# A change to a kernel

A Trainium2 kernel in raw Bass. Each change is traced through the code before it is run; then its result is given, and at the end why.

## The inputs

The reference program's inputs, by name, type and shape:

~~~text
x: float32 [8, 96, 64, 64]
L0_conv_in_proj_w: float32 [384, 96]
L0_conv_conv_w: float32 [192, 1, 4]
L0_conv_conv_b: float32 [192]
L0_conv_x_proj_w: float32 [38, 192]
L0_conv_dt_proj_w: float32 [192, 6]
L0_conv_dt_proj_b: float32 [192]
L0_conv_A_log: float32 [192, 16]
L0_conv_D: float32 [192]
L0_conv_out_proj_w: float32 [96, 192]
L0_conv_ln_gamma: float32 [96]
L0_conv_ln_beta: float32 [96]
L1_attn_Wqkv: float32 [96, 288]
L1_attn_bqkv: float32 [288]
L1_attn_Wff: float32 [96, 96]
L1_attn_bff: float32 [96]
L1_ffn_W1: float32 [384, 96]
L1_ffn_b1: float32 [384]
L1_ffn_W2: float32 [96, 384]
L1_ffn_b2: float32 [96]
~~~

## The kernel

This version passes the check below. Parts that the changes do not touch are left out, as marked.

~~~python
import numpy as np
import concourse.bass as bass
from concourse import mybir
from contextlib import ExitStack
B, C, L = 8, 96, 4096
INNER, STATE, TAPS, RANK = 192, 16, 4, 6
HEADS, HIDDEN = 6, 384
T = 512
CH = L // T
HALO = TAPS - 1
QUADS = C // 32
HALVES = INNER // C
SUB = 8
KS = 32 // SUB
BLOCKS = INNER // SUB
TRIPLES = BLOCKS // QUADS
HBLK = BLOCKS // HALVES
NDBU = 3
# ... lines 19 to 24 stand in the diff
def build(nc, I, out):
    f32, f32r, f16 = mybir.dt.float32, mybir.dt.float32r, mybir.dt.float16
    fp8 = mybir.dt.float8e5
# ... lines 28 to 31 left out
    with ctx:
        def sb(name, shape, dt=f32):
            return ctx.enter_context(nc.sbuf_tensor(name, shape, dt))
# ... lines 35 to 38 left out
        class Progress:
            def __init__(self, name, per=1):
                self.sem, self.per = sem(name), per
            def at(self, k, n=None):
                return k * self.per + (LEAD * self.per + (self.per if n is None else n))
# ... lines 44 to 52 left out
        wz = sb("wz", [C, INNER])
        wcv = sb("wcv", [C, TAPS, INNER])
        cb = sb("cb", [C, HALVES])
        dsk = sb("dsk", [C, HALVES])
        dtb = sb("dtb", [C, HALVES])
        wx = sb("wx", [C, HALVES, 128])
        dtw1 = sb("dtw1", [128, INNER], f32r)
        dtw2 = sb("dtw2", [128, INNER], f32r)
        selB = sb("selB", [128, 128], f32r)
        selC = sb("selC", [128, 128], f32r)
# ... lines 63 to 68 stand in the diff
        avg = sb("avg", [C, C])
        grp = sb("grp", [C, 2, C])
        ident = sb("ident", [C, C])
        mask = sb("mask", [C, C])
        gam = sb("gam", [C, 1])
        bet = sb("bet", [C, 1])
# ... lines 75 to 94 left out
        un = sb("un", [C, HALO + T])
        raw = sb("raw", [C, 4, T])
        xz = sb("xz", [C, 2, 4, T])
        st = sb("st", [128, T], f32r)
        Bb = sb("Bb", [128, 2, T])
        Cb = sb("Cb", [128, 2, T])
        xb = sb("xb", [C, HALVES, T])
        sp = sb("sp", [C, HALVES, T])
        dl, du = xb, sp
        rr = sb("rr", [C, 4, HALVES, T], f32r)
# ... lines 105 to 107 left out
        yv = sb("yv", [C, HALVES, T])
        xq = sb("xq", [C, T])
        sq = sb("sq", [C, T])
        rs = sb("rs", [C, T])
        tq = sb("tq", [C, T])
# ... lines 113 to 118 left out
        x1 = sb("x1", [C, T])
        x1s = nc.dram_tensor("x1s", (C, L), f32).ap()
        th = sb("th", [C + 1, CH, T])
        q8 = sb("q8", [C, T], fp8)
# ... lines 123 to 129 stand in the diff
        DU = [bank("DU0"), bank("DU1")]
        w_in = sem("w_in")
        w_clear = sem("w_clear")
# ... lines 133 to 141 left out
        o_out, x1_out, x1_in = sem("o_out"), sem("x1_out"), sem("x1_in")
        normed = Progress("normed")
        gset = Progress("gset")
        front_mm = Progress("front_mm", 4)
        front_ev = Progress("front_ev", 4)
        silued = Progress("silued")
        back_mm = Progress("back_mm", 5)
        back_ev = Progress("back_ev", 5)
        rest_st = Progress("rest_st")
        clamped = Progress("clamped")
        sp_exp, sp_ln = Progress("sp_exp"), Progress("sp_ln")
        delta_done, du_done = Progress("delta_done"), Progress("du_done")
        round_done = Progress("round_done", 2)
        rest_done = Progress("rest_done", 2)
        da_bc, du_bc = Progress("da_bc", BLOCKS), Progress("du_bc", BLOCKS)
        exp_done = Progress("exp_done", BLOCKS)
        tt_done = Progress("tt_done", BLOCKS)
        scanned = Progress("scanned", BLOCKS)
# ... lines 160 to 169 stand in the diff
        f_apply, f_x2, f_cen, f_sq, f_var = (Progress(n) for n in ("f_apply", "f_x2", "f_cen", "f_sq", "f_var"))
        f_ln, f_rs, f_q8 = (Progress(n) for n in ("f_ln", "f_rs", "f_q8"))
        f_up, f_h16, f_hb, f_h8 = Progress("f_up", 3), Progress("f_h16", 3), Progress("f_hb", 3), Progress("f_h8")
# ... lines 173 to 182 stand in the diff
        block = ctx.enter_context(nc.Block())
        def own_wait(eng):
            eng.sem_inc(passed, 1)
# ... lines 186 to 210 left out
        def _(sp_eng):
# ... lines 212 to 242 left out
            def batch(b, more):
# ... lines 244 to 255 left out
                sp_eng.wait_ge(hc_done.sem, hc_done.at(b * CH + CH - 1))
                sp_eng.dma_start(x2, x1s.rearrange("c (k t) -> c k t", t=T)).then_inc(x1_in, 16)
                for c in range(CH):
                    k = b * CH + c
                    sp_eng.wait_ge(f_out.sem, f_out.at(k))
                    sp_eng.dma_start(out[b, :, c * T:(c + 1) * T], yo[:, :]).then_inc(o_out, 16)
            batches(sp_eng, batch)
            sp_eng.wait_ge(o_out, 16 * (B * CH + 1))
        @block.gpsimd
        def _(pool):
            nc.gpsimd.memset(wx[:, :, :], 0.0).then_inc(w_clear, 1)
# ... lines 267 to 278 stand in the diff
                    pool.wait_ge(back_ev.sem, back_ev.at(g, 5))
                if j % QUADS == 0:
# ... lines 281 to 294 stand in the diff
            credit(nc.scalar, by_act)
            act.wait_ge(w_in, WEIGHTS_IN)
# ... lines 297 to 301 left out
            nc.scalar.activation(gt[:, 0, :], QA[0:C, 0:B], ACT.Square).then_inc(g_sq, 1)
            act.wait_ge(g_var, 1)
            act.wait_ge(w_ready, 1)
            nc.scalar.activation(gt[:, 2, :], QB[0:C, 0:B], ACT.Ln, bias=epsn[0:C, :]).then_inc(g_ln, 1)
            act.wait_ge(g_ln, 1)
            nc.scalar.activation(gsc[:, :], gt[:, 2, :], ACT.Exp, scale=-0.5).then_inc(g_scale, 1)
# ... lines 308 to 310 left out
            def set_batch(b):
                nc.scalar.copy(cgs[:, 0:1], gsc[:, bass.ds(b, 1)])
                nc.scalar.copy(cgs[:, 1:2], gsh[:, bass.ds(b, 1)]).then_inc(gset.sem, 1)
                act.wait_ge(gset.sem, gset.at(b))
            def norm(k, c, count):
                act.wait_ge(x_in, 16 * (count + 1))
                lo = HALO if c == 0 else 0
                if lo:
                    act.wait_ge(front_mm.sem, front_mm.at(k - 1))
                    nc.scalar.copy(un[:, 0:HALO], zero[0:C, 0:HALO])
                nc.scalar.activation(un[:, lo:], un[:, lo:], ACT.Identity, bias=cgs[:, 1:2],
# ... lines 322 to 333 stand in the diff
                act.wait_ge(gated.sem, gated.at(k - 2))
                nc.scalar.activation(xz[:, p, :, :], raw[:, :, :], ACT.Silu).then_inc(silued.sem, 1)
                nc.scalar.preload_act_table_set(EXP_LN)
            def round_bcd(k):
                act.wait_ge(back_mm.sem, back_mm.at(k, 1))
                act.wait_ge(back_mm.sem, back_mm.at(k - 1))
                nc.scalar.copy(st[:, :], P[:, :]).then_inc(back_ev.sem, 1)
# ... lines 341 to 347 stand in the diff
                if n == 0:
# ... lines 349 to 365 stand in the diff
                                     scale=A[:, j:j + 1]).then_inc(exp_done.sem, 1)
            def inv_std(k, n):
                act.wait_ge(post_mm.sem, post_mm.at(k, 2 + 2 * n))
                act.wait_ge(post_dve.sem, post_dve.at(k, 1) if n else post_dve.at(k - 1, 3))
                nc.scalar.activation(rs[:, :], QB[0:C, :], ACT.Ln, bias=epsn[0:C, :]).then_inc(post_ln.sem, 1)
                act.wait_ge(post_ln.sem, post_ln.at(k, n + 1))
                nc.scalar.activation(rs[:, :], rs[:, :], ACT.Exp, scale=-0.5).then_inc(post_act.sem, 1)
            def square(k, n):
# ... lines 374 to 383 stand in the diff
                nc.scalar.copy(tT[:, :, 0:C], QB[:, 0:4 * C].rearrange("p (a c) -> p a c", c=C))\
                    .then_inc(post_act.sem, 1)
            set_batch(0)
            norm(0, 0, 0)
            for n in range(4):
                front_evac(0, n)
            silu(0, 0)
            norm(1, 1, 1)
            round_bcd(0)
            dt_evac(0, 0)
            dt_evac(0, 1)
# ... lines 395 to 452 stand in the diff
                for s in range(CH + 4):
                    if 0 <= s - 1 < CH:
# ... lines 455 to 458 left out
                    if 0 <= s - 2 < CH:
# ... lines 460 to 462 left out
                        nc.scalar.activation(rs[:, :], DU[0][0:C, :], ACT.Ln, bias=epsn[0:C, :]).then_inc(f_ln.sem, 1)
                        act.wait_ge(f_ln.sem, f_ln.at(k))
                        nc.scalar.activation(rs[:, :], rs[:, :], ACT.Exp, scale=-0.5).then_inc(f_rs.sem, 1)
                    if 0 <= s - 3 < CH:
                        k = b * CH + s - 3
                        for m, bk in enumerate((DU[1], QA, QB)):
# ... lines 469 to 471 left out
                            nc.scalar.copy(h16[:, m, :], bk[:, :]).then_inc(f_h16.sem, 1)
                    if 0 <= s - 4 < CH:
# ... lines 474 to 476 left out
                        nc.scalar.copy(y16[:, :], P[0:C, :]).then_inc(f_y16.sem, 1)
            batches(act, batch)
        @block.vector
        def _(dve):
            steps = [0]
            def step(ins):
                steps[0] += 1
                ins.then_inc(w_dve, 1)
# ... lines 485 to 490 stand in the diff
            nc.vector.sem_inc(o_out, 16)
            for b in range(B):
                src = gx[b % 2]
                dve.wait_ge(gx_in[b % 2], 16 * (b // 2 + 1))
                for c in range(CH):
                    step(nc.vector.bn_stats(bst[:, c, :], src[:, c, :]))
                nc.vector.bn_aggr(mv[:, b, :], bst[:, :, :]).then_inc(gx_used, 1)
                dve.wait_ge(gx_used, b + 1)
            nc.vector.tensor_copy(gt[:, 3, :], mv[:, :, 0]).then_inc(g_mean, 1)
            dve.wait_ge(w_in, WEIGHTS_IN)
# ... lines 501 to 506 stand in the diff
            step(nc.vector.tensor_copy(dtw1[:, :], dtw))
            step(nc.vector.tensor_tensor(dtw2[:, :], dtw, dtw1[:, :], ALU.subtract))
            step(nc.vector.tensor_copy(selB[:, :], cst[:, 0:128]))
            step(nc.vector.tensor_copy(selC[:, :], cst[:, 128:256]))
            step(nc.vector.tensor_copy(selK[:, :, :], cst[:, 256:768].rearrange("p (k m) -> p k m", m=128)))
            step(nc.vector.tensor_scalar(w1q[:, :], w1f, 1.0, None, ALU.mult, saturate=False))
            step(nc.vector.tensor_scalar(w2q[:, :, :], w2f, 1.0, None, ALU.mult, saturate=False))
            step(nc.vector.tensor_scalar(b1h[:, :], b1f[:, :], 1.0, None, ALU.mult, saturate=False))
            step(nc.vector.tensor_scalar(b2h[:, :], b2f[:, :], 1.0, None, ALU.mult, saturate=False))
            step(nc.vector.tensor_copy(b1q[:, :], b1h[:, :]))
            nc.vector.tensor_copy(b2q[:, :], b2h[:, :]).then_inc(w_ready, 1)
            dve.wait_ge(g_sq, 1)
            nc.vector.tensor_tensor(gt[:, 1, :], gt[:, 0, :], mv[:, :, 1], ALU.add).then_inc(g_sum, 1)
            dve.wait_ge(g_scale, 1)
            nc.vector.scalar_tensor_tensor(out=gsh[:, :], in0=QA[0:C, B:2 * B], scalar=-1.0, in1=gsc[:, :],
# ... lines 522 to 541 stand in the diff
            def input_term(g, j, p):
                dve.wait_ge(scanned.sem, scanned.at(g, j + 1 - NDBU))
                dve.wait_ge(du_bc.sem, du_bc.at(g, j + 1))
                if j == 0:
                    dve.wait_ge(back_ev.sem, back_ev.at(g, 4))
                nc.vector.tensor_tensor(dbu[:, j % NDBU, :], DU[j % 2][:, :], Bb[:, p, :], ALU.mult)\
                    .then_inc(tt_done.sem, 1)
            def scan(g, j):
                dve.wait_ge(exp_done.sem, exp_done.at(g, j + 1))
                dve.wait_ge(tt_done.sem, tt_done.at(g, j + 1))
                dve.wait_ge(hc_done.sem, hc_done.at(g - 1, j + 1))
# ... lines 553 to 579 stand in the diff
                dve.wait_ge(post_dve.sem, post_dve.at(k - 1))
                if c == 0:
                    nc.vector.tensor_copy(G[:, :], QB[0:C + 1, 0:C + 1]).then_inc(post_dve.sem, 1)
                else:
# ... lines 584 to 590 stand in the diff
                dve.wait_ge(f_out.sem, f_out.at(b * CH - 1))
                dve.wait_ge(hc_done.sem, hc_done.at(b * CH - 1))
                nc.vector.memset(h[:, :, T - 1], 0.0).then_inc(h_zero.sem, 1)
# ... lines 594 to 600 stand in the diff
                        if j + 1 < BLOCKS:
                            input_term(g, j + 1, c % 2)
                        elif c + 1 < CH:
# ... lines 604 to 635 stand in the diff
                dve.wait_ge(fold_mm.sem, fold_mm.at(b, 1))
                nc.vector.tensor_copy(ga[:, :], QA[0:C + 1, 0:C]).then_inc(fold_ev.sem, 1)
                dve.wait_ge(fold_mm.sem, fold_mm.at(b, 2))
                nc.vector.tensor_tensor(gk[:, :], QB[0:C, 0:C], mask[:, :], ALU.mult).then_inc(fold_ev.sem, 1)
                dve.wait_ge(fold_mm.sem, fold_mm.at(b, 3))
                nc.vector.tensor_copy(gp[:, :], QA[0:C, 0:C]).then_inc(fold_ev.sem, 1)
                dve.wait_ge(fold_mm.sem, fold_mm.at(b, 4))
                nc.vector.tensor_copy(MT[:, :], QB[0:C + 1, 0:C]).then_inc(fold_ev.sem, 1)
                dve.wait_ge(x1_in, (b + 1) * 16)
                for s in range(CH + 5):
# ... lines 646 to 669 left out
                    if 0 <= s - 4 < CH:
# ... lines 671 to 675 left out
                        nc.vector.tensor_tensor(yo[:, :], y16[:, :], x2[:, s - 4, :], ALU.add).then_inc(f_out.sem, 1)
            batches(dve, batch)
        @block.tensor
        def _(pe):
            mm = nc.tensor.matmul
            credit(nc.tensor, by_pe)
            def one(o, left, right):
                return mm(o, left, right, start=True, stop=True)
            pe.wait_ge(g_mean, 1)
            pe.wait_ge(w_in, WEIGHTS_IN)
            one(QA[0:C, 0:B], grp[:, 1, :], gt[:, 3, :])
            one(QA[0:C, B:2 * B], grp[:, 0, :], gt[:, 3, :]).then_inc(g_dist, 1)
            pe.wait_ge(g_sum, 1)
            one(QB[0:C, 0:B], grp[:, 0, :], gt[:, 1, :]).then_inc(g_var, 1)
            pe.wait_ge(w_ready, 1)
            pe.wait_ge(g_shift, 1)
# ... lines 692 to 730 stand in the diff
                    pe.wait_ge(sk_in[c % 2], sk_value(g, c))
                    if c == 0:
                        pe.wait_ge(f_rs.sem, f_rs.at(g - 1))
                        pe.wait_ge(f_h16.sem, f_h16.at(g - 1))
                pe.wait_ge(tt_done.sem, tt_done.at(g, j - 1))
                one(DU[j % 2][:, :], selK[64:128, kk, :], sk[64:128, c % 2, half * QUADS + q, :])\
                    .then_inc(du_bc.sem, 1)
            def spread_delta(g, j, c):
                half, q, kk = block_of(j)
# ... lines 740 to 743 left out
                pe.wait_ge(scanned.sem, scanned.at(g, j - 1))
                one(DA[j % 2][:, :], selK[0:64, kk, :], sk[0:64, c % 2, half * QUADS + q, :])\
                    .then_inc(da_bc.sem, 1)
            def sk_value(g, c):
                return (g - c) * (STACK_IN // 2) + (c // 2 + 1) * STACK_IN
            def sum_states(g, t, c):
# ... lines 750 to 776 stand in the diff
                one(QA[0:C, :], cen[:, :], x1[:, :]).then_inc(post_mm.sem, 1)
            def to_tokens(k, c):
                pe.wait_ge(post_dve.sem, post_dve.at(k, 3))
                for a in range(T // 128):
                    last = nc.tensor.transpose(QB[:, a * C:(a + 1) * C], th[0:C, c, a * 128:(a + 1) * 128],
# ... lines 782 to 788 stand in the diff
            def front_all(k):
                z_proj(k, 0)
                z_proj(k, 1)
                for v in range(HALVES):
# ... lines 793 to 809 stand in the diff
                        if j + 1 < BLOCKS:
                            spread_du(g, j + 1, c)
# ... lines 812 to 851 stand in the diff
                to_tokens(k, c)
                gram(k)
                pe.wait_ge(post_dve.sem, post_dve.at(k))
                one(QA[0:C + 1, 0:C], G[:, :], wkv[:, 0:C]).then_inc(fold_mm.sem, 1)
                pe.wait_ge(fold_ev.sem, fold_ev.at(b, 1))
                one(QB[0:C, 0:C], wkv[:, C:2 * C], ga[:, :]).then_inc(fold_mm.sem, 1)
                pe.wait_ge(fold_ev.sem, fold_ev.at(b, 2))
                one(QA[0:C, 0:C], gk[:, :], wff[:, :]).then_inc(fold_mm.sem, 1)
                pe.wait_ge(fold_ev.sem, fold_ev.at(b, 3))
                one(QB[0:C + 1, 0:C], wqT[:, :], gp[:, :]).then_inc(fold_mm.sem, 1)
# ... lines 862 to 868 stand in the diff
                    if s < CH:
                        k = b * CH + s
                        pe.wait_ge(f_x2.sem, f_x2.at(k - 1))
                        one(Y[0:C, :], MT[:, :], th[:, s, :]).then_inc(f_apply.sem, 1)
                    if 0 <= s - 1 < CH:
# ... lines 874 to 876 left out
                        one(DA[(s - 1) % 2][0:C, :], cen[:, :], x2[:, s - 1, :]).then_inc(f_cen.sem, 1)
                    if 0 <= s - 2 < CH:
# ... lines 879 to 881 left out
                        one(DU[0][0:C, :], avg[:, :], sq[:, :]).then_inc(f_var.sem, 1)
# ... lines 883 to 889 left out
                    if 0 <= s - 4 < CH:
# ... lines 891 to 894 left out
                        for m in range(3):
                            last = mm(P[0:C, :], w2q[:, m, :], h8[:, m, :], start=(m == 0), stop=(m == 2))
# ... lines 897 to 952 left out
~~~

## The check

Each version is built for the chip and then run in the instruction-level simulator with its race detector on. The run must end, and the outputs must be finite and agree with the reference within bounds. A version can fail by a data race, a semaphore race, a deadlock, NaN or inf, wrong values, a read of memory that it has not written, or a refusal by the build. The simulator fills memory that was never written with NaN and refuses most reads of bytes that still belong to an earlier tile. The race detector takes semaphore waits and drains, with what follows from them, as order. Queue order serves between TensorE's matmuls and transposes, except in the row-tile case below; on another engine it does not order a compute instruction's write after an earlier compute instruction's read, whatever the distance. It also counts as data races, when nothing orders them, two engines on one PSUM bank and 32-partition quadrant, reads included; two matmuls from different row tiles of one tiling mode into one bank and quadrant; and two Pool instructions in which different Q7 cores both read or both write the same 16 partitions, the cores being counted from each operand's start partition. A wait on an engine's compute instruction covers its earlier compute instructions. Most reads of SBUF or PSUM bytes last written under another tensor's name are refused, padding included.

## Change 1, to the kernel above

~~~diff
--- before.py
+++ after.py
@@ -19,6 +19,11 @@
 NHC = 6
 CLAMP = 20.0
 LEAD = 2
+PE_AT = dict(sums=6, sum6=0, sum7=3, skip0=9, skip1=20, out0=1, out1=7, var0=11, cen=16, var1=19,
+             tr=0, gram=2, xp0=8, xp1=9, dt0=12, dt1=13, z0=6, z1=9, bb=14, cc=15, c0=16, c1=20)
+ACT_AT = dict(silu=6, bcd=9, dt0=12, dt1=13, soft=15, bb=14, cc=16, part0=18, part1=19, norm=4, z0=7, z1=9,
+              c0=20, c1=0, sq0=8, rs0=11, sq1=17, rs1=20, copy=1)
+DVE_AT = dict(gate0=15, gate1=4, bcd=10, clamp=14, delta=16, du=17, rest0=18, rest1=19, t=12, x1=13, th=20, gram=3)
 def block_of(j):
     half, i = divmod(j, HBLK)
     return half, i % QUADS, i // QUADS
@@ -63,6 +68,8 @@
         selK = sb("selK", [128, KS, 128], f32r)
         sumsel = sb("sumsel", [128, KS, 32])
         A = sb("A", [128, BLOCKS])
+        wd = sb("wd", [C, HALVES, C])
+        rounded = sb("rounded", [128, 1])
         wo = sb("wo", [C, HALVES, C])
         wom = sb("wom", [C, HALVES])
         cen = sb("cen", [C, C])
@@ -123,7 +130,7 @@
         h16 = sb("h16", [128, 3, T], f16)
         h8 = sb("h8", [128, 3, T], fp8)
         y16 = sb("y16", [C, T], f16)
-        yo = sb("yo", [C, T])
+        yo = tq
         x2 = h[0:C, 0:CH, :]
         Y, P, QA, QB = bank("Y"), bank("P"), bank("QA"), bank("QB")
         DA = [bank("DA0"), bank("DA1")]
@@ -160,10 +167,9 @@
         hc_done = Progress("hc_done", BLOCKS)
         summed = Progress("summed", TRIPLES)
         h_zero = Progress("h_zero")
-        y_ev = Progress("y_ev", 2)
-        gated = Progress("gated")
+        gated = Progress("gated", 2)
         post_mm = Progress("post_mm", 6)
-        post_act = Progress("post_act", 6)
+        post_act = Progress("post_act", 5)
         post_ln = Progress("post_ln", 2)
         post_dve = Progress("post_dve", 4)
         fold_mm, fold_ev = Progress("fold_mm", 4), Progress("fold_ev", 4)
@@ -173,10 +179,10 @@
         f_down, f_y16, f_yb, f_out = (Progress(n) for n in ("f_down", "f_y16", "f_yb", "f_out"))
         by_act = [normed, gset, front_ev, silued, back_ev, sp_exp, sp_ln, round_done, exp_done, post_act,
                   post_ln, f_sq, f_ln, f_rs, f_h16, f_y16]
-        by_dve = [rest_st, delta_done, du_done, rest_done, tt_done, scanned, h_zero, y_ev, gated, post_dve,
+        by_dve = [rest_st, delta_done, du_done, rest_done, tt_done, scanned, h_zero, gated, post_dve, clamped,
                   f_x2, f_q8, f_hb, f_h8, f_yb, f_out, fold_ev]
         by_pe = [front_mm, back_mm, da_bc, du_bc, summed, post_mm, fold_mm, f_apply, f_cen, f_var, f_up, f_down]
-        by_pool = [clamped, hc_done]
+        by_pool = [hc_done]
         def credit(eng, sems):
             for s in sems:
                 eng.sem_inc(s.sem, LEAD * s.per)
@@ -267,12 +273,6 @@
             nc.gpsimd.memset(dtw, 0.0).then_inc(w_clear, 1)
             nc.gpsimd.memset(tT[:, :, :], 1.0).then_inc(w_clear, 1)
             credit(nc.gpsimd, by_pool)
-            def clamp(k):
-                pool.wait_ge(back_ev.sem, back_ev.at(k, 3))
-                pool.wait_ge(rest_done.sem, rest_done.at(k - 1))
-                pool.wait_ge(round_done.sem, round_done.at(k - 1))
-                own_wait(nc.gpsimd)
-                nc.gpsimd.tensor_scalar(sp[:, :, :], xb[:, :, :], CLAMP, None, ALU.min).then_inc(clamped.sem, 1)
             def product(g, j, p):
                 pool.wait_ge(scanned.sem, scanned.at(g, j + 1))
                 if j == 0:
@@ -281,14 +281,11 @@
                     pool.wait_ge(summed.sem, summed.at(g, j // QUADS - NHC // QUADS + 1))
                 nc.gpsimd.tensor_tensor(hc[:, j % NHC, :], h[:, j, :], Cb[:, p, :], ALU.mult)\
                     .then_inc(hc_done.sem, 1)
-            clamp(0)
             def batch(b, more):
                 for c in range(CH):
                     g = b * CH + c
                     for j in range(BLOCKS):
                         product(g, j, c % 2)
-                        if j == 10 and (c + 1 < CH or more):
-                            clamp(g + 1)
             batches(pool, batch)
         @block.scalar
         def _(act):
@@ -322,12 +319,13 @@
                                      scale=cgs[:, 0:1]).then_inc(normed.sem, 1)
             def front_evac(k, n):
                 act.wait_ge(front_mm.sem, front_mm.at(k, n + 1))
+                src = (QB if n < 2 else P)[0:C, :]
                 if n == 0:
                     act.wait_ge(silued.sem, silued.at(k - 1))
                 if n < 2:
-                    nc.scalar.copy(raw[:, 2 + n, :], P[0:C, :]).then_inc(front_ev.sem, 1)
+                    nc.scalar.copy(raw[:, 2 + n, :], src).then_inc(front_ev.sem, 1)
                 else:
-                    nc.scalar.activation(raw[:, n - 2, :], P[0:C, :], ACT.Identity,
+                    nc.scalar.activation(raw[:, n - 2, :], src, ACT.Identity,
                                          bias=cb[:, n - 2:n - 1]).then_inc(front_ev.sem, 1)
             def silu(k, p):
                 act.wait_ge(front_ev.sem, front_ev.at(k))
@@ -341,7 +339,7 @@
             def dt_evac(k, half):
                 act.wait_ge(back_mm.sem, back_mm.at(k, 2 + half))
                 act.wait_ge(rest_done.sem, rest_done.at(k - 1))
-                nc.scalar.activation(xb[:, half, :], P[0:C, :], ACT.Identity,
+                nc.scalar.activation(xb[:, half, :], (P, QB)[half][0:C, :], ACT.Identity,
                                      bias=dtb[:, half:half + 1]).then_inc(back_ev.sem, 1)
             def bc_evac(k, n, p):
                 act.wait_ge(back_mm.sem, back_mm.at(k, 4 + n))
@@ -349,17 +347,16 @@
                     act.wait_ge(tt_done.sem, tt_done.at(k - 2))
                 else:
                     act.wait_ge(hc_done.sem, hc_done.at(k - 2))
-                nc.scalar.copy((Bb, Cb)[n][:, p, :], P[:, :]).then_inc(back_ev.sem, 1)
+                nc.scalar.copy((Bb, Cb)[n][:, p, :], (P, QB)[n][:, :]).then_inc(back_ev.sem, 1)
             def softplus(k):
                 act.wait_ge(clamped.sem, clamped.at(k))
                 nc.scalar.activation(sp[:, :, :], sp[:, :, :], ACT.Exp).then_inc(sp_exp.sem, 1)
                 act.wait_ge(sp_exp.sem, sp_exp.at(k))
                 nc.scalar.activation(sp[:, :, :], sp[:, :, :], ACT.Ln, bias=1.0).then_inc(sp_ln.sem, 1)
-            def round_parts(k):
-                act.wait_ge(delta_done.sem, delta_done.at(k))
-                nc.scalar.copy(rr[:, 0, :, :], dl[:, :, :]).then_inc(round_done.sem, 1)
-                act.wait_ge(du_done.sem, du_done.at(k))
-                nc.scalar.copy(rr[:, 2, :, :], du[:, :, :]).then_inc(round_done.sem, 1)
+            def round_part(k, n):
+                (done, src) = ((delta_done, dl), (du_done, du))[n]
+                act.wait_ge(done.sem, done.at(k))
+                nc.scalar.copy(rr[:, 2 * n, :, :], src[:, :, :]).then_inc(round_done.sem, 1)
             def exp_block(g, j):
                 act.wait_ge(da_bc.sem, da_bc.at(g, j + 1))
                 nc.scalar.activation(DA[j % 2][:, :], DA[j % 2][:, :], ACT.Exp,
@@ -374,10 +371,6 @@
                 act.wait_ge(post_mm.sem, post_mm.at(k, 1 + 2 * n))
                 act.wait_ge(post_mm.sem, post_mm.at(k, 2) if n else post_mm.at(k - 1, 4))
                 nc.scalar.activation(sq[:, :], QA[0:C, :], ACT.Square).then_inc(post_act.sem, 1)
-            def affine(k):
-                act.wait_ge(post_dve.sem, post_dve.at(k, 1))
-                nc.scalar.activation(tq[:, :], tq[:, :], ACT.Identity, bias=bet[:, :],
-                                     scale=gam[:, :]).then_inc(post_act.sem, 1)
             def token_copy(k):
                 act.wait_ge(post_mm.sem, post_mm.at(k, 5))
                 act.wait_ge(post_mm.sem, post_mm.at(k - 1, 6))
@@ -395,58 +388,67 @@
             bc_evac(0, 0, 0)
             bc_evac(0, 1, 0)
             softplus(0)
-            round_parts(0)
+            round_part(0, 0)
+            round_part(0, 1)
             for n in range(4):
                 front_evac(1, n)
             def batch(b, more):
                 for c in range(CH):
                     g = b * CH + c
-                    back, front, post = c + 1 < CH or more, c + 2 < CH or more, c > 0
+                    back, front = c + 1 < CH or more, c + 2 < CH or more
+                    post, post2 = c > 0, c > 1
                     p = (c + 1) % 2
                     for j in range(BLOCKS):
                         exp_block(g, j)
+                        if post2 and j == ACT_AT["copy"]:
+                            token_copy(g - 2)
+                        if post and j == ACT_AT["sq0"]:
+                            square(g - 1, 0)
+                        if post and j == ACT_AT["rs0"]:
+                            inv_std(g - 1, 0)
+                        if post and j == ACT_AT["sq1"]:
+                            square(g - 1, 1)
+                        if post and j == ACT_AT["rs1"]:
+                            inv_std(g - 1, 1)
                         if back:
-                            if j == 5:
+                            if j == ACT_AT["c1"] and c > 0:
+                                front_evac(g + 1, 3)
+                            if j == ACT_AT["silu"]:
                                 silu(g + 1, p)
-                            if j == 7:
+                            if j == ACT_AT["bcd"]:
                                 round_bcd(g + 1)
-                            if j in (10, 11):
-                                dt_evac(g + 1, j - 10)
-                            if j in (13, 14):
-                                bc_evac(g + 1, j - 13, p)
-                            if j == 12:
+                            if j == ACT_AT["dt0"]:
+                                dt_evac(g + 1, 0)
+                            if j == ACT_AT["dt1"]:
+                                dt_evac(g + 1, 1)
+                            if j == ACT_AT["soft"]:
                                 softplus(g + 1)
-                            if j == 16:
+                            if j == ACT_AT["bb"]:
+                                bc_evac(g + 1, 0, p)
+                            if j == ACT_AT["cc"]:
+                                bc_evac(g + 1, 1, p)
+                            if j == ACT_AT["part0"]:
                                 act.wait_ge(sk_in[c % 2], (b * (CH // 2) + (c // 2 + 1)) * STACK_IN)
-                                round_parts(g + 1)
+                                round_part(g + 1, 0)
+                            if j == ACT_AT["part1"]:
+                                round_part(g + 1, 1)
                         if front:
-                            if j == 6:
+                            if j == ACT_AT["norm"]:
                                 if c + 2 == CH:
                                     set_batch(b + 1)
                                 norm(g + 2, (c + 2) % CH, g + 2)
-                            if j in (11, 12):
-                                front_evac(g + 2, j - 11)
-                            if j == 19:
+                            if j == ACT_AT["z0"]:
+                                front_evac(g + 2, 0)
+                            if j == ACT_AT["z1"]:
+                                front_evac(g + 2, 1)
+                            if j == ACT_AT["c0"]:
                                 front_evac(g + 2, 2)
-                            if j == 23:
-                                front_evac(g + 2, 3)
-                        if post:
-                            if j == 8:
-                                square(g - 1, 0)
-                            if j == 11:
-                                inv_std(g - 1, 0)
-                            if j == 14:
-                                affine(g - 1)
-                            if j == 17:
-                                square(g - 1, 1)
-                            if j == 19:
-                                inv_std(g - 1, 1)
-                            if j == 22:
-                                token_copy(g - 1)
                 k = b * CH + CH - 1
+                token_copy(k - 1)
+                if more:
+                    front_evac(k + 2, 3)
                 square(k, 0)
                 inv_std(k, 0)
-                affine(k)
                 square(k, 1)
                 inv_std(k, 1)
                 token_copy(k)
@@ -485,6 +487,8 @@
                 dve.wait_ge(w_dve, steps[0])
             step(nc.vector.memset(epsn[:, :], 1e-5))
             step(nc.vector.memset(zero[:, :], 0.0))
+            for q in range(4):
+                step(nc.vector.memset(rounded[32 * q:32 * q + 32, :], -float(q % 2)))
             step(nc.vector.memset(th[C:C + 1, :, :], 1.0))
             credit(nc.vector, by_dve)
             nc.vector.sem_inc(x1_out, 16)
@@ -501,6 +505,8 @@
             for t in range(TAPS):
                 step(nc.vector.tensor_tensor(wcv[:, t, :], wxm, cwb[:, t, :], ALU.mult))
             step(nc.vector.reduce_sum(wom[:, :], wo[:, :, :], AX.X))
+            for v in range(HALVES):
+                step(nc.vector.tensor_scalar(wd[:, v, :], ident[:, :], dsk[:, v:v + 1], None, ALU.mult))
             step(nc.vector.tensor_scalar(wom[:, :], wom[:, :], 1.0 / C, None, ALU.mult))
             for v in range(HALVES):
                 step(nc.vector.tensor_scalar(wo[:, v, :], wo[:, v, :], wom[:, v:v + 1], None, ALU.subtract))
@@ -522,20 +528,24 @@
                                            op0=ALU.mult, op1=ALU.mult).then_inc(g_shift, 1)
             def rest_bcd(k):
                 dve.wait_ge(back_ev.sem, back_ev.at(k, 1))
-                for q in (32, 96):
-                    last = nc.vector.tensor_tensor(st[q:q + 32, :], P[q:q + 32, :], st[q:q + 32, :], ALU.subtract)
-                last.then_inc(rest_st.sem, 1)
-            def delta(k, p):
+                nc.vector.scalar_tensor_tensor(out=st[:, :], in0=st[:, :], scalar=rounded[:, :], in1=P[:, :],
+                                               op0=ALU.mult, op1=ALU.add).then_inc(rest_st.sem, 1)
+            def clamp(k):
+                dve.wait_ge(back_ev.sem, back_ev.at(k, 3))
+                dve.wait_ge(rest_done.sem, rest_done.at(k - 1))
+                dve.wait_ge(round_done.sem, round_done.at(k - 1))
+                nc.vector.tensor_scalar(sp[:, :, :], xb[:, :, :], CLAMP, None, ALU.min).then_inc(clamped.sem, 1)
+            def delta(k):
                 dve.wait_ge(sp_ln.sem, sp_ln.at(k))
                 dve.wait_ge(rest_done.sem, rest_done.at(k - 1))
                 dve.wait_ge(round_done.sem, round_done.at(k - 1))
                 nc.vector.tensor_tensor(dl[:, :, :], xb[:, :, :], sp[:, :, :], ALU.max).then_inc(delta_done.sem, 1)
+            def delta_u(k, p):
                 dve.wait_ge(delta_done.sem, delta_done.at(k))
                 dve.wait_ge(silued.sem, silued.at(k))
                 nc.vector.tensor_tensor(du[:, :, :], dl[:, :, :], xz[:, p, 0:2, :], ALU.mult).then_inc(du_done.sem, 1)
             def rest(k, n):
                 dve.wait_ge(round_done.sem, round_done.at(k, n + 1))
-                dve.wait_ge(du_done.sem, du_done.at(k))
                 src = (dl, du)[n]
                 nc.vector.tensor_tensor(rr[:, 2 * n + 1, :, :], src[:, :, :], rr[:, 2 * n, :, :], ALU.subtract)\
                     .then_inc(rest_done.sem, 1)
@@ -553,27 +563,28 @@
                 dve.wait_ge(scanned.sem, scanned.at(g - 1, j + 1))
                 nc.vector.tensor_tensor_scan(h[:, j, :], DA[j % 2][:, :], dbu[:, j % NDBU, :], h[:, j, T - 1:T],
                                              ALU.mult, ALU.add).then_inc(scanned.sem, 1)
-            def skip(k, half, p):
+            def gate(k, half, p):
                 dve.wait_ge(summed.sem, summed.at(k, TRIPLES // 2 * (half + 1)))
                 if half == 0:
                     dve.wait_ge(post_mm.sem, post_mm.at(k - 1, 1))
-                nc.vector.scalar_tensor_tensor(out=yv[:, half, :], in0=xz[:, p, half, :], scalar=dsk[:, half:half + 1],
-                                               in1=Y[0:C, :], op0=ALU.mult, op1=ALU.add).then_inc(y_ev.sem, 1)
-            def gate(k, p):
-                dve.wait_ge(y_ev.sem, y_ev.at(k))
-                nc.vector.tensor_tensor(yv[:, :, :], yv[:, :, :], xz[:, p, 2:4, :], ALU.mult).then_inc(gated.sem, 1)
-            def scale_out(k):
+                nc.vector.tensor_tensor(yv[:, half, :], Y[0:C, :], xz[:, p, 2 + half, :], ALU.mult)\
+                    .then_inc(gated.sem, 1)
+            def scale_out(k, c):
                 dve.wait_ge(post_act.sem, post_act.at(k, 2))
                 dve.wait_ge(post_dve.sem, post_dve.at(k - 1, 2))
-                nc.vector.tensor_tensor(tq[:, :], QA[0:C, :], rs[:, :], ALU.mult).then_inc(post_dve.sem, 1)
+                if c == 0:
+                    dve.wait_ge(o_out, (k + 1) * 16)
+                nc.vector.scalar_tensor_tensor(out=tq[:, :], in0=QA[0:C, :], scalar=gam[:, :], in1=rs[:, :],
+                                               op0=ALU.mult, op1=ALU.mult).then_inc(post_dve.sem, 1)
             def add_x(k, c):
-                dve.wait_ge(post_act.sem, post_act.at(k, 3))
+                dve.wait_ge(post_dve.sem, post_dve.at(k, 1))
                 dve.wait_ge(xq_in, (k + 1) * 16)
                 dve.wait_ge(x1_out, (k + 1) * 16)
                 dve.wait_ge(post_mm.sem, post_mm.at(k - 1, 3))
-                nc.vector.tensor_tensor(x1[:, :], tq[:, :], xq[:, :], ALU.add).then_inc(post_dve.sem, 1)
+                nc.vector.scalar_tensor_tensor(out=x1[:, :], in0=tq[:, :], scalar=bet[:, :], in1=xq[:, :],
+                                               op0=ALU.add, op1=ALU.add).then_inc(post_dve.sem, 1)
             def token_norm(k, c):
-                dve.wait_ge(post_act.sem, post_act.at(k, 5))
+                dve.wait_ge(post_act.sem, post_act.at(k, 4))
                 nc.vector.tensor_tensor(th[0:C, c, :], QA[0:C, :], rs[:, :], ALU.mult).then_inc(post_dve.sem, 1)
             def gram(k, c):
                 dve.wait_ge(post_mm.sem, post_mm.at(k, 6))
@@ -584,7 +595,9 @@
                     nc.vector.tensor_tensor(G[:, :], QB[0:C + 1, 0:C + 1], G[:, :], ALU.add)\
                         .then_inc(post_dve.sem, 1)
             rest_bcd(0)
-            delta(0, 0)
+            clamp(0)
+            delta(0)
+            delta_u(0, 0)
             rest(0, 0)
             rest(0, 1)
             def batch(b, more):
@@ -594,7 +607,7 @@
                 dve.wait_ge(h_zero.sem, h_zero.at(b))
                 for c in range(CH):
                     g = b * CH + c
-                    back, post = c + 1 < CH or more, c > 0
+                    back, post, post2 = c + 1 < CH or more, c > 0, c > 1
                     if c == 0:
                         input_term(g, 0, 0)
                     for j in range(BLOCKS):
@@ -604,32 +617,35 @@
                             input_term(g + 1, 0, (c + 1) % 2)
                         scan(g, j)
                         if post:
-                            if j == 3:
-                                skip(g - 1, 1, (c - 1) % 2)
-                                gate(g - 1, (c - 1) % 2)
-                            if j == 11:
-                                scale_out(g - 1)
-                            if j == 14:
+                            if j == DVE_AT["gram"] and post2:
+                                gram(g - 2, c - 2)
+                            if j == DVE_AT["gate1"]:
+                                gate(g - 1, 1, (c - 1) % 2)
+                            if j == DVE_AT["t"]:
+                                scale_out(g - 1, c - 1)
+                            if j == DVE_AT["x1"]:
                                 add_x(g - 1, c - 1)
-                            if j == 20:
+                            if j == DVE_AT["th"]:
                                 token_norm(g - 1, c - 1)
-                            if j == 23:
-                                gram(g - 1, c - 1)
                         if back:
-                            if j == 7:
+                            if j == DVE_AT["bcd"]:
                                 rest_bcd(g + 1)
-                            if j == 14:
-                                delta(g + 1, (c + 1) % 2)
-                            if j == 16:
+                            if j == DVE_AT["clamp"]:
+                                clamp(g + 1)
+                            if j == DVE_AT["delta"]:
+                                delta(g + 1)
+                            if j == DVE_AT["du"]:
+                                delta_u(g + 1, (c + 1) % 2)
+                            if j == DVE_AT["rest0"]:
                                 rest(g + 1, 0)
-                            if j == 17:
+                            if j == DVE_AT["rest1"]:
                                 rest(g + 1, 1)
-                        if j == 18:
-                            skip(g, 0, c % 2)
+                        if j == DVE_AT["gate0"]:
+                            gate(g, 0, c % 2)
                 k, c = b * CH + CH - 1, CH - 1
-                skip(k, 1, c % 2)
-                gate(k, c % 2)
-                scale_out(k)
+                gram(k - 1, c - 1)
+                gate(k, 1, c % 2)
+                scale_out(k, c)
                 add_x(k, c)
                 token_norm(k, c)
                 gram(k, c)
@@ -692,39 +708,36 @@
             def z_proj(k, n):
                 if n == 0:
                     pe.wait_ge(normed.sem, normed.at(k))
-                    pe.wait_ge(back_ev.sem, back_ev.at(k - 1, 3))
+                    pe.wait_ge(back_ev.sem, back_ev.at(k - 2))
                 else:
                     pe.wait_ge(front_ev.sem, front_ev.at(k, 1))
-                one(P[0:C, :], wz[:, n * C:(n + 1) * C], un[:, HALO:]).then_inc(front_mm.sem, 1)
+                one(QB[0:C, :], wz[:, n * C:(n + 1) * C], un[:, HALO:]).then_inc(front_mm.sem, 1)
             def conv(k, v, t):
                 if t == 0:
                     if v == 0:
-                        pe.wait_ge(front_ev.sem, front_ev.at(k, 2))
-                        pe.wait_ge(back_ev.sem, back_ev.at(k - 1))
+                        pe.wait_ge(back_ev.sem, back_ev.at(k - 1, 4))
                     else:
                         pe.wait_ge(front_ev.sem, front_ev.at(k, 3))
                 last = mm(P[0:C, :], wcv[:, t, v * C:(v + 1) * C], un[:, t:t + T], start=(t == 0), stop=(t == TAPS - 1))
                 if t == TAPS - 1:
                     last.then_inc(front_mm.sem, 1)
-            def x_proj(k, c, p):
-                pe.wait_ge(silued.sem, silued.at(k))
-                if c == 1:
-                    pe.wait_ge(f_y16.sem, f_y16.at(k - 2))
-                for v in range(HALVES):
-                    last = mm(P[:, :], wx[:, v, :], xz[:, p, v, :], start=(v == 0), stop=(v == HALVES - 1))
-                last.then_inc(back_mm.sem, 1)
+            def x_proj(k, c, p, v):
+                if v == 0:
+                    pe.wait_ge(silued.sem, silued.at(k))
+                    if c == 1:
+                        pe.wait_ge(f_y16.sem, f_y16.at(k - 2))
+                last = mm(P[:, :], wx[:, v, :], xz[:, p, v, :], start=(v == 0), stop=(v == HALVES - 1))
+                if v == HALVES - 1:
+                    last.then_inc(back_mm.sem, 1)
             def dt_proj(k, v):
                 if v == 0:
                     pe.wait_ge(rest_st.sem, rest_st.at(k))
-                else:
-                    pe.wait_ge(back_ev.sem, back_ev.at(k, 2))
-                mm(P[0:C, :], dtw1[:, v * C:(v + 1) * C], st[:, :], start=True, stop=False)
-                mm(P[0:C, :], dtw2[:, v * C:(v + 1) * C], st[:, :], start=False, stop=True).then_inc(back_mm.sem, 1)
-            def spread_bc(k, n, z_before):
-                if n == 0 and z_before:
-                    pe.wait_ge(front_ev.sem, front_ev.at(k + 1, 2))
-                pe.wait_ge(back_ev.sem, back_ev.at(k, 3 + n))
-                one(P[:, :], (selB, selC)[n][:, :], st[:, :]).then_inc(back_mm.sem, 1)
+                o = (P, QB)[v][0:C, :]
+                mm(o, dtw1[:, v * C:(v + 1) * C], st[:, :], start=True, stop=False)
+                mm(o, dtw2[:, v * C:(v + 1) * C], st[:, :], start=False, stop=True).then_inc(back_mm.sem, 1)
+            def spread_bc(k, n):
+                pe.wait_ge(back_ev.sem, back_ev.at(k, 2 + n))
+                one((P, QB)[n][:, :], (selB, selC)[n][:, :], st[:, :]).then_inc(back_mm.sem, 1)
             def spread_du(g, j, c):
                 half, q, kk = block_of(j)
                 if j == 0:
@@ -750,27 +763,28 @@
                 kk = t % KS
                 pe.wait_ge(hc_done.sem, hc_done.at(g, QUADS * (t + 1)))
                 if t == 0:
-                    pe.wait_ge(y_ev.sem, y_ev.at(g - 1))
+                    pe.wait_ge(gated.sem, gated.at(g - 1))
                     if c == 0:
                         pe.wait_ge(f_x2.sem, f_x2.at(g - 1))
                 if t == KS:
-                    pe.wait_ge(y_ev.sem, y_ev.at(g, 1))
+                    pe.wait_ge(gated.sem, gated.at(g, 1))
                 for q in range(QUADS):
                     last = mm(Y[32 * q:32 * q + 32, :], sumsel[:, kk, :], hc[:, (QUADS * t + q) % NHC, :],
                               start=(kk == 0), stop=(kk == KS - 1))
                 last.then_inc(summed.sem, 1)
-            def out_proj(k, c):
-                pe.wait_ge(gated.sem, gated.at(k))
-                pe.wait_ge(post_dve.sem, post_dve.at(k - 1, 3))
-                if c == 0:
-                    pe.wait_ge(f_h16.sem, f_h16.at(k - 1))
-                for v in range(HALVES):
-                    last = mm(QA[0:C, :], wo[:, v, :], yv[:, v, :], start=(v == 0), stop=(v == HALVES - 1))
-                last.then_inc(post_mm.sem, 1)
+            def add_skip(p, v):
+                mm(Y[0:C, :], wd[:, v, :], xz[:, p, v, :], start=False, stop=False)
+            def out_proj(k, c, v):
+                pe.wait_ge(gated.sem, gated.at(k, v + 1))
+                if v == 0:
+                    pe.wait_ge(post_dve.sem, post_dve.at(k - 1, 3))
+                    if c == 0:
+                        pe.wait_ge(f_h16.sem, f_h16.at(k - 1))
+                last = mm(QA[0:C, :], wo[:, v, :], yv[:, v, :], start=(v == 0), stop=(v == HALVES - 1))
+                if v == HALVES - 1:
+                    last.then_inc(post_mm.sem, 1)
             def variance(k, n):
-                pe.wait_ge(post_act.sem, post_act.at(k, 4 if n else 1))
-                if n == 0:
-                    pe.wait_ge(post_dve.sem, post_dve.at(k - 1))
+                pe.wait_ge(post_act.sem, post_act.at(k, 3 if n else 1))
                 one(QB[0:C, :], avg[:, :], sq[:, :]).then_inc(post_mm.sem, 1)
             def centre(k, c):
                 pe.wait_ge(post_dve.sem, post_dve.at(k, 2))
@@ -782,7 +796,7 @@
                                                ident[:, :])
                 last.then_inc(post_mm.sem, 1)
             def gram(k):
-                pe.wait_ge(post_act.sem, post_act.at(k, 6))
+                pe.wait_ge(post_act.sem, post_act.at(k, 5))
                 for a in range(T // 128):
                     last = mm(QB[0:C + 1, 0:C + 1], tT[:, a, :], tT[:, a, :], start=(a == 0), stop=(a == T // 128 - 1))
                 last.then_inc(post_mm.sem, 1)
@@ -793,17 +807,19 @@
                     for t in range(TAPS):
                         conv(k, v, t)
             front_all(0)
-            x_proj(0, 0, 0)
+            x_proj(0, 0, 0, 0)
+            x_proj(0, 0, 0, 1)
             dt_proj(0, 0)
             dt_proj(0, 1)
-            spread_bc(0, 0, False)
-            spread_bc(0, 1, False)
+            spread_bc(0, 0)
+            spread_bc(0, 1)
             pe.wait_ge(back_ev.sem, back_ev.at(0))
             front_all(1)
             def batch(b, more):
                 for c in range(CH):
                     g = b * CH + c
-                    back, front, post = c + 1 < CH or more, c + 2 < CH or more, c > 0
+                    back, front = c + 1 < CH or more, c + 2 < CH or more
+                    post, post2 = c > 0, c > 1
                     if c == 0:
                         spread_du(g, 0, 0)
                     for j in range(BLOCKS):
@@ -812,40 +828,76 @@
                         spread_delta(g, j, c)
                         if j + 1 == BLOCKS and c + 1 < CH:
                             spread_du(g + 1, 0, c + 1)
-                        if post and j in (0, 3):
-                            sum_states(g - 1, 6 + j // 3, c - 1)
-                        if j >= 6 and j % 3 == 0:
-                            sum_states(g, j // 3 - 2, c)
+                        if post2 and j == PE_AT["tr"]:
+                            to_tokens(g - 2, c - 2)
+                        if post2 and j == PE_AT["gram"]:
+                            gram(g - 2)
+                        if post and j == PE_AT["sum6"]:
+                            sum_states(g - 1, 6, c - 1)
+                        if post and j == PE_AT["sum7"]:
+                            sum_states(g - 1, 7, c - 1)
+                        for t in range(6):
+                            if j == PE_AT["sums"] + 3 * t:
+                                sum_states(g, t, c)
+                        if j == PE_AT["skip0"]:
+                            add_skip(c % 2, 0)
+                        if j == PE_AT["skip1"]:
+                            add_skip(c % 2, 1)
                         if post:
-                            if j == 7:
-                                out_proj(g - 1, c - 1)
-                            if j == 10:
+                            if j == PE_AT["out0"]:
+                                out_proj(g - 1, c - 1, 0)
+                            if j == PE_AT["out1"]:
+                                out_proj(g - 1, c - 1, 1)
+                            if j == PE_AT["var0"]:
+                                pe.wait_ge(back_ev.sem, back_ev.at(g))
+                                if front:
+                                    pe.wait_ge(front_ev.sem, front_ev.at(g + 2, 2))
                                 variance(g - 1, 0)
-                            if j == 16:
+                            if j == PE_AT["cen"]:
                                 centre(g - 1, c - 1)
-                            if j == 18:
+                            if j == PE_AT["var1"]:
+                                if back:
+                                    pe.wait_ge(back_ev.sem, back_ev.at(g + 1))
                                 variance(g - 1, 1)
-                            if j == 22:
-                                to_tokens(g - 1, c - 1)
-                            if j == 23:
-                                gram(g - 1)
                         if back:
-                            if j == 6:
-                                x_proj(g + 1, c + 1, (c + 1) % 2)
-                            if j in (9, 10):
-                                dt_proj(g + 1, j - 9)
-                            if j in (13, 14):
-                                spread_bc(g + 1, j - 13, front)
+                            if j == PE_AT["xp0"]:
+                                x_proj(g + 1, c + 1, (c + 1) % 2, 0)
+                            if j == PE_AT["xp1"]:
+                                x_proj(g + 1, c + 1, (c + 1) % 2, 1)
+                            if j == PE_AT["dt0"]:
+                                dt_proj(g + 1, 0)
+                            if j == PE_AT["dt1"]:
+                                if post:
+                                    pe.wait_ge(post_ln.sem, post_ln.at(g - 1, 1))
+                                else:
+                                    pe.wait_ge(front_ev.sem, front_ev.at(g + 2, 2))
+                                dt_proj(g + 1, 1)
+                            if j == PE_AT["bb"]:
+                                spread_bc(g + 1, 0)
+                            if j == PE_AT["cc"]:
+                                spread_bc(g + 1, 1)
                         if front:
-                            if j in (11, 12):
-                                z_proj(g + 2, j - 11)
-                            if j >= 15 and j < 23:
-                                conv(g + 2, (j - 15) // TAPS, (j - 15) % TAPS)
+                            if j == PE_AT["z0"]:
+                                if post2:
+                                    pe.wait_ge(post_dve.sem, post_dve.at(g - 2))
+                                if c == 0:
+                                    pe.wait_ge(f_h16.sem, f_h16.at(g - 1))
+                                z_proj(g + 2, 0)
+                            if j == PE_AT["z1"]:
+                                z_proj(g + 2, 1)
+                            for v in range(HALVES):
+                                for t in range(TAPS):
+                                    if j == PE_AT[("c0", "c1")[v]] + t:
+                                        conv(g + 2, v, t)
                 c = CH - 1
                 k = b * CH + c
+                to_tokens(k - 1, c - 1)
+                gram(k - 1)
                 sum_states(k, 6, c)
                 sum_states(k, 7, c)
-                out_proj(k, c)
+                out_proj(k, c, 0)
+                out_proj(k, c, 1)
+                pe.wait_ge(post_dve.sem, post_dve.at(k - 1))
                 variance(k, 0)
                 centre(k, c)
                 variance(k, 1)
@@ -862,7 +914,7 @@
                 pe.wait_ge(fold_ev.sem, fold_ev.at(b, 4))
                 pe.wait_ge(scanned.sem, scanned.at(k))
                 pe.wait_ge(tt_done.sem, tt_done.at(k))
-                pe.wait_ge(y_ev.sem, y_ev.at(k))
+                pe.wait_ge(gated.sem, gated.at(k))
                 if more:
                     pe.wait_ge(front_ev.sem, front_ev.at(k + 2))
                 for s in range(CH + 4):
~~~

### Trace

**Step 1. Hunks in order.**
- Schedule tables `PE_AT`, `ACT_AT` and `DVE_AT` are added.
- `wd` (768 B per partition) and `rounded` (4 B) are added. `yo = tq` removes a 2048 B tensor.
- `y_ev` goes, `gated` becomes 2 per chunk, and `post_act` goes from 6 to 5. `clamped` moves from Pool to DVE.
- Pool loses `clamp`.
- ACT: z evacuates from `QB`, dt1 and the C spread evacuate from `QB`, `round_part` is split, `affine` is gone, and token copies are delayed to g-2.
- DVE: `rounded` and `wd` set-up, one-instruction `rest_bcd`, `clamp`, split `delta`, direct `gate`, fused `scale_out` and `add_x`, `gram` delayed.
- PE: `QB` is shared by z, dt1, cc, variance, tokens and gram. `add_skip` goes into `Y`; `x_proj` and `out_proj` are split in two.

**Step 2. Space and new operands.** SBUF use shrinks by over 1 KiB. `wd` is written by DVE `step`s from `ident` and `dsk` after `w_in` and before `w_ready`, which PE waits for. `rounded` is filled at partitions 0, 32, 64 and 96 before use. Each fused DVE instruction has one PSUM tensor at most: `P` in `rest_bcd`, `QA` in `scale_out`, none in `add_x`. The operands are legal.

**Step 3. `rest_bcd` values.** `-float(q % 2)` gives -0.0, -1, -0.0, -1. Quadrants 0 and 2 get `st*(-0.0)+P`, which is P rounded into f32r as before. Quadrants 1 and 3 get P - st. All 128 rows of `P` are written by `x_proj`, and `round_bcd` wrote all of `st`. The ACT read of `P` precedes through `back_ev.at(k, 1)`. The arithmetic matches the old code.

**Step 4. Does `add_skip` accumulate properly?** KS = 4. Sums run at j = 6, 9, 12, 15 for t = 0..3, at 18 and 21 for t = 4, 5, and at 0 and 3 of the next chunk for t = 6, 7. At j=9 the order is sum t=1, then `add_skip(.., 0)`. At j=20 `add_skip(.., 1)` falls between t=4 and t=5. Both are `start=False` on quadrants 0-2, where t=0 or t=4 has cleared and set every column's bits, so they add. The PSUM page of the Trainium skill gives exactly this rule per quadrant and column. Both kinds of matmul start at row 0 (K=128 and K=96), so no different row tiles arise. `gate` half 0 waits `summed` 4 (PE j=15) and half 1 waits 8 (next j=3), each after its skip. t=4 waits `gated.at(g, 1)`, and t=0 waits both halves of g-1. (Y + D·x)·z is the old result.

**Step 5. Is `xz` slot p overwritten under `add_skip`?** `silu(g+2)` waits `gated.at(k - 2)`, now two counts, the second following `summed` 8 and hence skip1. PE saw `silued(g)` in `x_proj(g)`. No overlap.

**Step 6. `QB`, middle chunk (c=3).**
- j=0 tokens(g-2): waits `post_dve.at(k, 3)`, and that `token_norm` follows the last `rs` read of `QB`.
- j=2 gram: waits `post_act` 5.
- j=6 z0: waits `post_dve.at(g - 2)` and `back_ev.at(k-2)` = `back_ev(g)`.
- j=9 z1: waits `front_ev` 1.
- j=11 var0: waits `front_ev.at(g + 2, 2)`.
- j=13 dt1: waits `post_ln.at(g - 1, 1)`.
- j=15 cc: waits `back_ev` 3, which is dt1's evacuation.
- j=19 var1: waits `back_ev.at(g + 1)`.

Every write follows the previous reader.

**Step 7. `QB`, edges.** At c=0, z0 waits `f_h16.at(g - 1)` and dt1 waits `front_ev.at(g + 2, 2)`. At c=1, z0's `back_ev(g)` covers cc. In the last batch at c=6 and 7 there is no z0. Is var0(g-1) then ordered after DVE's `gram(g-2)` read, given that `variance` dropped its `post_dve` wait? var0 waits `post_act.at(k, 1)`; that square waits `out_proj`'s increment, which waits `gated` 2, incremented by DVE at j=4 after gram at j=3. A wait covers the engine's earlier instructions, so it is ordered. At batch end `post_dve.at(k - 1)` is explicit.

**Step 8. `P`.** `x_proj` follows `silued(g+1)`, hence all of `front_ev(g+1)`, and `f_y16` is waited after a batch. dt0 waits `rest_st`, bb waits `back_ev` 2, conv v=0 waits `back_ev.at(k - 1, 4)`, and conv v=1 waits `front_ev` 3. No other `P` matmul falls between the `x_proj` halves at 8 and 9.

**Step 9. `QA`.** The `out_proj` halves are at j=1 and 7 with no other `QA` write between. The first waits `post_dve.at(k-1, 3)`. `centre` waits `post_dve` 2, and `scale_out` waits `post_act` 2, so ACT and DVE reads of the bank do not overlap.

**Step 10. Counter order.** `post_mm` 5 and 6 of g-2 come at j=0 and 2, before count 1 of g-1 at j=7. `post_act` 5 at ACT j=1 precedes the square at 8. `post_dve` 4 at DVE j=3 precedes `scale_out` at 12. c=1 skips g-2, since the batch end did it; the batch end does k-1 and k. `front_evac(.., 3)` runs at j=0 of the next chunk, or after the loop for k+2 when c=7, and c=0 skips it. Each happens once.

**Step 11. `yo = tq`.** `o_out` starts at 16 and gains 16 per output. `scale_out` at c=0 with k=8b waits (8b+1)·16, all prior outputs. Later chunks follow that. `add_x`'s read of `tq` precedes the feed-forward write of `yo` through `post_dve` 2, centre, ACT and `post_act` 4. The o_out wait before each `yo` write is in left-out lines, which the diff does not touch.

**Step 12. `xb`, `sp`, `rr`.** `clamp` waits `rest_done` and `round_done` of k-1. `delta` overwrites `xb` after `sp_ln`, which follows `clamped`. `delta_u` waits `delta_done`. `rest(k, 0)` lost `du_done` but reads only `dl` and part 0 of `rr`, covered by `round_done` 1. For n=1, `round_done` 2 implies `du_done`. `yv` half 1 is covered by half 0's earlier `post_mm.at(k - 1, 1)` wait.

**Step 13. Cyclic waits?**
- PE9 → ACT9 bcd → DVE10 → PE12 dt0 → ACT12.
- ACT11 → PE13 → ACT13 → DVE14 clamp → ACT15 → DVE16, 17 → ACT18, 19 → DVE18, 19.
- PE14 waits ACT12, and ACT14 waits PE14. PE15 sums need Pool 11. DVE15 waits PE15, and PE18 waits DVE15.
- PE16 waits DVE13, ACT17 waits PE16, PE19 waits ACT17, ACT20 waits PE19, and DVE20 waits ACT20.
- Chunk start: PE0, ACT1, PE2, DVE3, DVE4 (needs PE3), ACT6, PE6, ACT7, PE7.

Within an iteration PE issues the spreads first, so ACT j and DVE j never need PE beyond j. Pool's product 6 needs sum t=0 at PE6, which of Pool's products needs only product 2. Prologue: clamp(0) stands between dt evacuation and softplus. Tail: tokens(k-1), copy, gram, sums, gate and out agree across engines. The SP stack loads are left out; they now start a little later, but the `sk_in` wait for g+1 is at PE j=23. No cycle appears.

**Step 14. Weighing.** No fault is found. The riskiest new access is var0 into `QB` in the last batch without the `post_dve` wait, closed by `pe.wait_ge(gated.sem, gated.at(k, v + 1))` behind DVE's gram. Next is the accumulating skip into `Y`, closed by its place between start and stop. What remains is left-out SP lines. The forecast is a pass.

Verdict before the run: it passes the check (chance of passing: 86 in 100).

### Result

The version passed the check.

## Why change 1 passed

A near version failed with a data race:

~~~text
PsumBankConflict: PSUM bank conflict (core 0): Activation READ(QB) and the earlier PE WRITE(QB) both use PSUM bank 3, partitions 0-31, and nothing orders them: the earlier instruction is PE instruction #22 and engine Activation is only synchronized with PE instructions through #21.
Prior Instruction I-25260 :  PE Matmult wait:S[back_ev]>=10 out=[dt.float32@QB_set:[[512, 96], [1, 512]]] in=[dt.float32@un_set+3:[[515, 96], [1, 512]], dt.float32@wz_set:[[192, 96], [1, 96]]] start_tensor_calc=True stop_tensor_calc=True tile_size=(128, 128) tile_position=(0, 0)  update:S[front_mm]++1
[cut]
~~~

From that version to this one:

~~~diff
--- before.py
+++ after.py
@@ -814,4 +814,5 @@
             spread_bc(0, 0)
             spread_bc(0, 1)
+            pe.wait_ge(back_ev.sem, back_ev.at(0))
             front_all(1)
             def batch(b, more):
~~~

The most fragile place is the prologue. `spread_bc(0, 1)` writes `QB`, and `bc_evac(0, 1, 0)` reads it on ScalarE. `front_all(1)` then starts with `z_proj(1, 0)`, which now also writes `QB`. Its own guard is `back_ev.at(k - 2)`. For k=1 that is -5 + 10 + 5 = 10, which the opening credit of 10 already meets. Its `normed` wait is no help either, because `norm(1, 1, 1)` stands before `bc_evac` in ScalarE's order.

The order comes from `pe.wait_ge(back_ev.sem, back_ev.at(0))`, which waits for 15, the fifth evacuation of chunk 0.

The near version lacks only that line. Its message prints the matmul with `wait:S[back_ev]>=10`, reading `un` and `wz`, which is `z_proj(1, 0)`. The ScalarE reader is not named. It is likely `bc_evac(0, 1, 0)`, since `spread_bc(0, 1)` already waits for 13, past the `dt_evac(0, 1)` read.

The rule comes from the message and the PSUM page of the Trainium skill: two engines on one bank and quadrant need an order. In the steady loop `z_proj(g + 2, 0)` waits `back_ev.at(g)`, which covers `bc_evac(g, 1)`, the last of chunk g's `QB` reads that `back_ev` counts. In the kernel before the change z wrote `P` and waited `back_ev.at(k - 1, 3)`.

On a chip. No chip run of this version is shown, and a pass in the simulator leaves that open.

The trace in hindsight. The forecast was right. Steps 6 and 7 decided it by following `QB` through a middle chunk and the batch edges. Neither went through `front_all(1)` in the prologue, where `back_ev.at(k - 2)` is only 10 and one separate wait carries the order. Step 13 looked at the prologue for deadlock alone, and step 14 named var0 as the riskiest access. The pass was therefore reached without closing the place that the near run exposes. No step states a falsehood. The result settles for the simulator the doubts about the left-out stack loads (step 13) and the left-out `o_out` wait before `yo` (step 11), which rested on unseen lines.

To carry over. When a matmul output moves to a PSUM bank that other results share, and its wait reaches back two chunks, evaluate that wait in the prologue too. A value equal to the opening credit orders none of the work that the semaphore counts, so find the separate wait that does.
